# A change to a kernel

A Trainium2 kernel in raw Bass. Each change is traced through the code before it is run; then its result is given, and at the end why.

## The inputs

From the reference program:

~~~python
kernel_name = 'mk_xattn_ffn_d2_seqx_r8_035b3a'
~~~

The reference program's inputs, by name, type and shape:

~~~text
x: float32 [8, 256, 128]
ctx_1024: float32 [8, 256, 128]
mask_1x1xSxS2_ik0: int32 [1, 1, 256, 256]
L0_xattn_wq_w: float32 [128, 128]
L0_xattn_wq_b: float32 [128]
L0_xattn_wk_w: float32 [128, 128]
L0_xattn_wk_b: float32 [128]
L0_xattn_wv_w: float32 [128, 128]
L0_xattn_wv_b: float32 [128]
L0_xattn_out_w: float32 [128, 128]
L0_xattn_out_b: float32 [128]
L0_ffn_router_w: float32 [128, 8]
L0_ffn_router_b: float32 [8]
L0_ffn_w1: float32 [8, 128, 512]
L0_ffn_b1: float32 [8, 512]
L0_ffn_w2: float32 [8, 512, 128]
L0_ffn_b2: float32 [8, 128]
L1_xattn_w_q: float32 [128, 128]
L1_xattn_b_q: float32 [128]
L1_xattn_w_k: float32 [128, 128]
L1_xattn_b_k: float32 [128]
L1_xattn_w_v: float32 [128, 128]
L1_xattn_b_v: float32 [128]
L1_xattn_w_o: float32 [128, 128]
L1_xattn_b_o: float32 [128]
L1_ffn_centroids: float32 [8, 128]
L1_ffn_ln_g: float32 [128]
L1_ffn_ln_b: float32 [128]
L1_ffn_w1: float32 [8, 128, 512]
L1_ffn_b1: float32 [8, 512]
L1_ffn_w2: float32 [8, 512, 128]
L1_ffn_b2: float32 [8, 128]
~~~

## The kernel

This version passes the check below. Parts that the changes do not touch are left out, as marked.

~~~python
from contextlib import ExitStack
import concourse.bass as bass
from concourse import mybir
F32 = mybir.dt.float32
BF16 = mybir.dt.bfloat16
I32 = mybir.dt.int32
ALU = mybir.AluOpType
ACT = mybir.ActivationFunctionType
AX = mybir.AxisListType
P = 128
B, S, D = 8, 256, 128
H, HD = 16, 8
NT = B * S // P
T = B * S
E = 8
CAP = T // E
F = 512
FC = F // P
PARTS = 3
PAIRS = PARTS * PARTS * HD
ROWS = PAIRS + PARTS
VW = HD + 1
CH = 512
NCH = T // CH
BIG = float(2 ** 47)
EPS = 1e-5
AUG = D + E
LOOK = [3, 3, 3, 3, 3, 1, 0, 0]
class Chain:
    def __init__(self, eng, sem):
        self.eng, self.sem, self.n = eng, sem, 0
    def link(self, ins):
        self.n += 1
        ins.then_inc(self.sem, 1)
        self.eng.wait_ge(self.sem, self.n)
class LoopChain:
    def __init__(self, eng, sem, it, per, start=0):
        self.eng, self.sem, self.it, self.per, self.n = eng, sem, it, per, start
    def link(self, ins):
        self.n += 1
        ins.then_inc(self.sem, 1)
        self.eng.wait_ge(self.sem, self.it * self.per + self.n)
def build(nc, a, out):
    ctx = ExitStack()
    with ctx:
        def sb(name, shape, dt=F32):
            return ctx.enter_context(nc.sbuf_tensor(name, shape, dt))
        def sem(name):
            return ctx.enter_context(nc.semaphore(name))
        def dram(name, shape, dt=F32):
            return nc.dram_tensor(name, shape, dt, kind="Internal").ap()
        ps = ctx.enter_context(nc.psum_tensor("ps", [P, 8, 512], F32))
        kimg = [dram(f"kimg{l}", [B * PARTS * HD, H * S], BF16) for l in range(2)]
        qimg = [dram(f"qimg{l}", [B * PARTS * HD, H * S], BF16) for l in range(2)]
# ... lines 55 to 58 left out
        identf = sb("identf", [P, P])
# ... lines 60 to 71 left out
        diag = sb("diag", [P, H, P], BF16)
        dist = sb("dist", [P, 2, S])
        maski = sb("maski", [P, 2, S], I32)
        mz = sb("mz", [P, 2, S])
# ... lines 76 to 78 left out
        bias = sb("bias", [P, 2, S], BF16)
# ... lines 80 to 83 left out
        on = sb("on", [P, NT, D])
# ... lines 85 to 89 left out
        v9 = [sb(f"v9_{l}", [P, NT, H, VW]) for l in range(2)]
        fbuf = sb("fbuf", [P, 2, CH])
        rbuf = sb("rbuf", [P, 2, CH])
        parts = sb("parts", [P, 3, PARTS, CH], BF16)
        qs = sb("qs", [P, 2, H * S], BF16)
        ks = sb("ks", [P, 2, H * S], BF16)
        pbuf = sb("pbuf", [P, 2, 1024])
        vb = sb("vb", [P, 2, 2 * H * VW])
        mx = sb("mx", [P, 2, 2 * H])
        m3 = sb("m3", [2 * H, 2, PARTS, P], BF16)
        mr = sb("mr", [2 * H, P])
        rec = sb("rec", [P, 2, 2 * H])
# ... lines 102 to 148 left out
        hb = pbuf[:].rearrange("p a (c s) -> p a c s", c=FC)
# ... lines 150 to 165 left out
        img_written = [sem(f"img_written{i}") for i in range(3)]
# ... lines 167 to 200 left out
        at = [{n: sem(f"{n}{l}") for n in
               ("stk00", "stk01", "stk10", "stk11", "vcopy", "mx_ps", "mx_red", "mxT", "mx_split",
                "mrow0", "mrow1", "st_ps", "exp_done", "pv_done", "o_norm", "own_split")}
              for l in range(2)]
        def dview(ap, i=None):
            return ap.rearrange("b s d -> (b s) d").rearrange("(i p) d -> p i d", p=P)
# ... lines 207 to 210 left out
        N_SMALL = 9 + 4 + 4
        block = ctx.enter_context(nc.Block())
        phases = {}
        def meet(eng):
            phases[eng] = phases.get(eng, 0) + 1
            eng.drain().then_inc(phase, 1)
            eng.wait_ge(phase, 5 * phases[eng])
        def bcast(ap, n):
            return ap.unsqueeze(0).to_broadcast([P, n])
        @block.sync
        def _(sp):
# ... lines 222 to 253 left out
            def write_images(first, imgs):
                for n in range(first, first + NCH * len(imgs)):
                    img = imgs[(n - first) // NCH]
                    c = n % NCH
                    sp.wait_ge(p3_ready, n + 1)
                    for bb in range(2):
                        for i in range(PARTS):
                            row = ((2 * c + bb) * PARTS + i) * HD
                            sp.dma_start(img[row:row + HD, :].rearrange("d (h s) -> h d s", h=H),
                                         parts[:, n % 3, i, bb * S:bb * S + S]
                                         ).then_inc(img_written[n % 3], 16)
                for n in range(first + NCH * len(imgs) - 3, first + NCH * len(imgs)):
                    sp.wait_ge(img_written[n % 3], 96 * (n // 3 + 1))
            def load_stack(l, b, par, half, it=None):
                cols = slice(half * 2048, half * 2048 + 2048)
                s = at[l][f"stk{par}{half}"]
                r0 = b * (PARTS * HD)
                for pa in range(PARTS):
                    rows = slice(pa * 24, pa * 24 + 24)
                    sp.dma_start(qs[rows, par, cols], qimg[l][bass.ds(r0, 24), cols]).then_inc(s, 16)
                    for pc in range(PARTS):
                        k0 = pa * 24 + pc * HD
                        sp.dma_start(ks[k0:k0 + HD, par, cols],
                                     kimg[l][bass.ds(r0 + pa * HD, HD), cols]).then_inc(s, 16)
            def max_rows(l, par):
                for i in range(PARTS):
                    sp.dma_start(qs[PAIRS + i:PAIRS + i + 1, par, :], m3[:, par, i, :]
                                 ).then_inc(at[l][f"mrow{par}"], 16)
            def attention(l):
                A = at[l]
                for b in range(2):
                    for half in range(2):
                        load_stack(l, b, b, half)
                sp.wait_ge(A["mx_split"], 1)
                max_rows(l, 0)
                with sp.Fori(0, B // 2 - 1) as it:
                    for par in range(2):
                        b = sp.snap(it * 2 + (par + 2))
                        v4 = sp.snap(it * 16 + (8 * par + 4))
                        v8 = sp.snap(it * 16 + (8 * par + 8))
                        vs = sp.snap(it * 2 + (par + 2))
                        sp.wait_ge(A["st_ps"], v4)
                        load_stack(l, b, par, 0)
                        sp.wait_ge(A["mx_split"], vs)
                        max_rows(l, 1 - par)
                        sp.wait_ge(A["st_ps"], v8)
                        load_stack(l, b, par, 1)
                sp.wait_ge(A["mx_split"], B)
                max_rows(l, 1)
# ... lines 303 to 336 left out
        def _(pe):
            ring = [0]
            def fill(instructions):
                n = ring[0]
                ring[0] += 1
                if n >= 6:
                    pe.wait_ge(drained, n - 5)
                for f in instructions:
                    last = f(ps[:, n % 6, :])
                last.then_inc(filled, 1)
            def tiles(src, lo_, n=4, width=P):
                return [lambda bank, j=j: pe.transpose(bank[:, j * P:j * P + P], src(lo_ + j), identf[:])
                        for j in range(n)]
            def project(w, srcT, c):
                return [lambda bank: pe.matmul(bank, wT[:, w, :], srcT[:, c * CH:c * CH + CH],
                                               start=True, stop=True)]
            def transpose_x():
                for c in range(4):
                    fill(tiles(lambda i: xn[:, i, 0:D], 4 * c))
# ... lines 356 to 393 left out
            def attention(l):
                A = at[l]
                def value(it, per, c):
                    return c if it is None else it * per + c
                def max_head(it, b2_, par, h):
                    m = 16 * b2_ + h
                    if it is not None or m >= 2:
                        pe.wait_ge(A["mx_red"], value(it, 32, m - 1))
                    if h % 8 == 0:
                        pe.wait_ge(A[f"stk{par}{h // 8}"], value(it, 192, 192 * (b2_ // 2 + 1)))
                    bank = ps[:, h % 2, :]
                    for st in range(2):
                        o = bank[:, st * S:st * S + S]
                        mm = pe.matmul(o, qs[0:PAIRS, par, h * S + st * P:h * S + st * P + P],
                                       ks[0:PAIRS, par, h * S:h * S + S], start=True, stop=l == 1)
                        if l == 0:
                            mm = pe.matmul(o, diag[:, h, :], bias[:, st, :], start=False, stop=True)
                    mm.then_inc(A["mx_ps"], 1)
                def scores(it, b2_, par, g):
                    u = 8 * b2_ + g
                    if it is not None or u >= 2:
                        pe.wait_ge(A["exp_done"], value(it, 16, u - 1))
                    if g == 0:
                        pe.wait_ge(A[f"mrow{par}"], value(it, 48, 48 * (b2_ // 2 + 1)))
                    for hh in range(2):
                        h = 2 * g + hh
                        for tt in range(2):
                            o = ps[:, 2 + 2 * (g % 2) + hh, tt * S:tt * S + S]
                            mm = pe.matmul(o, ks[0:ROWS, par, h * S + tt * P:h * S + tt * P + P],
                                           qs[0:ROWS, par, h * S:h * S + S], start=True, stop=l == 1)
                            if l == 0:
                                mm = pe.matmul(o, diag[:, h, :], biasT[:, tt, :], start=False, stop=True)
                    mm.then_inc(A["st_ps"], 1)
                def values(it, b2_, par, g):
                    u = 8 * b2_ + g
                    pe.wait_ge(A["exp_done"], value(it, 16, u + 1))
                    if g == 0:
                        pe.wait_ge(A["vcopy"], value(it, 2, b2_ + 1))
                        if it is not None or b2_ >= 2:
                            pe.wait_ge(A["o_norm"], value(it, 4, 2 * (b2_ - 1)))
                    for hh in range(2):
                        h = 2 * g + hh
                        for st in range(2):
                            for tt in range(2):
                                p0 = hh * 512 + tt * S + st * P
                                mm = pe.matmul(
                                    ps[:, 6 + par, (st * H + h) * VW:(st * H + h + 1) * VW],
                                    pbuf[:, g % 2, p0:p0 + P],
                                    vb[:, par, (tt * H + h) * VW:(tt * H + h + 1) * VW],
                                    start=tt == 0, stop=tt == 1)
                    mm.then_inc(A["pv_done"], 1)
                def turn_maxima(it, b2_, par):
                    pe.wait_ge(A["mx_red"], value(it, 32, 16 * (b2_ + 1)))
                    if it is not None or b2_ >= 2:
                        pe.wait_ge(A["mx_split"], value(it, 2, b2_ - 1))
                        pe.wait_ge(A["o_norm"], value(it, 4, 2 * (b2_ - 1)))
                    pe.transpose(ps[0:2 * H, 6 + par, 2 * H * VW:2 * H * VW + P], mx[:, par, :],
                                 identf[:]).then_inc(A["mxT"], 1)
                def batch(it, b2_, par, ahead):
                    h = 0
                    for g in range(H // 2):
                        if ahead:
                            for _ in range(LOOK[g]):
                                max_head(it, b2_ + 1, 1 - par, h)
                                h += 1
                        scores(it, b2_, par, g)
                        if ahead and g == 6:
                            turn_maxima(it, b2_ + 1, 1 - par)
                        if g >= 1:
                            values(it, b2_, par, g - 1)
                    values(it, b2_, par, H // 2 - 1)
                for h in range(H):
                    max_head(None, 0, 0, h)
                turn_maxima(None, 0, 0)
                batch(None, 0, 0, True)
                with pe.Fori(0, B // 2 - 1) as it:
                    batch(it, 1, 1, True)
                    batch(it, 2, 0, True)
                batch(None, B - 1, 1, False)
            def project_out(l):
                for c in range(4):
                    fill(tiles(lambda i: on[:, i, :], 4 * c))
                for c in range(4):
                    pe.wait_ge(drained, ring[0] - 3 + c)
                    if c >= 2:
                        pe.wait_ge(v_free, 8 + 4 * l + c - 1)
                    for j in range(4):
                        i = 4 * c + j
                        mm = pe.matmul(ps[:, 6 + c % 2, j * P:j * P + P], xT[:, i * P:i * P + P],
                                       wT[:, 4 * l + 3, :], start=True, stop=True)
                    mm.then_inc(out_full, 1)
# ... lines 485 to 503 left out
                def hidden(e):
                    n = 8 * l + e
                    pe.wait_ge(xg_ready, n + 1)
                    if e == 0:
                        pe.wait_ge(ld[f"ffn{l}"], [48, 32][l])
                    if n >= 2:
                        pe.wait_ge(h_ready, 4 * (n - 1))
                    for c in range(FC):
                        mm = pe.matmul(ps[:, 2 + 2 * (e % 2) + c // 2,
                                          (c % 2) * CAP:(c % 2) * CAP + CAP],
                                       w1[:, e, c * P:c * P + P], xg[:, e % 2, :],
                                       start=True, stop=True)
                        if c % 2 == 1:
                            mm.then_inc(h_full, 1)
# ... lines 518 to 586 left out
        def _(act):
# ... lines 588 to 598 left out
            def drain_x():
                for c in range(4):
                    drain(xT[:, c * CH:c * CH + CH]).then_inc(drained, 1)
# ... lines 602 to 625 left out
            def attention(l):
                A = at[l]
                scale = 1.0 if l == 0 else HD ** -0.5
                def pair(it, n):
                    act.wait_ge(A["st_ps"], n + 1 if it is None else it * 16 + (n + 1))
                    if it is not None or n >= 2:
                        act.wait_ge(A["pv_done"], n - 1 if it is None else it * 16 + (n - 1))
                    act.activation(pbuf[:, n % 2, :], ps[:, 2 + 2 * (n % 2):4 + 2 * (n % 2), :]
                                   .rearrange("p a b -> p (a b)"), ACT.Exp, bias=0.0, scale=scale
                                   ).then_inc(A["exp_done"], 1)
                for n in range(8):
                    pair(None, n)
                with act.Fori(0, B // 2 - 1) as it:
                    for n in range(8, 24):
                        pair(it, n)
                for n in range(8 * B - 8, 8 * B):
                    pair(None, n)
            def ffn(l):
                def hidden(e):
                    n = 8 * l + e
                    if n >= 2:
                        act.wait_ge(y_full, n - 1)
                    for c in range(FC):
                        act.wait_ge(h_full, 2 * n + c // 2 + 1)
                        act.activation(hb[:, e % 2, c, :],
                                       ps[:, 2 + 2 * (e % 2) + c // 2,
                                          (c % 2) * CAP:(c % 2) * CAP + CAP],
                                       [ACT.Relu, ACT.Gelu_apprx_tanh][l],
                                       bias=b1T[:, l, e * FC + c:e * FC + c + 1], scale=1.0
                                       ).then_inc(h_ready, 1)
                for e in range(E):
                    hidden(e)
# ... lines 658 to 686 left out
        def _(ve):
# ... lines 688 to 719 left out
            ve.wait_ge(ld["small"], 16 * N_SMALL)
# ... lines 721 to 752 left out
            def attention(l):
                A = at[l]
                def value(it, per, c):
                    return c if it is None else it * per + c
                def reduce_head(it, b2_, par, h):
                    ve.wait_ge(A["mx_ps"], value(it, 32, 16 * b2_ + h + 1))
                    ve.tensor_reduce(mx[:, par, 2 * h:2 * h + 2],
                                     ps[:, h % 2, :].rearrange("p (a b) -> p a b", a=2), AX.X,
                                     ALU.max, negate=True).then_inc(A["mx_red"], 1)
                def split_max(it, b2_, par):
                    ch = [4 * b2_]
                    def lk(ins):
                        ch[0] += 1
                        ins.then_inc(A["own_split"], 1)
                        ve.wait_ge(A["own_split"], value(it, 8, ch[0]))
                    src = ps[0:2 * H, 6 + par, 2 * H * VW:2 * H * VW + P]
                    ve.wait_ge(A["mxT"], value(it, 2, b2_ + 1))
                    if it is not None or b2_ >= 2:
                        ve.wait_ge(A[f"mrow{par}"], value(it, 48, 48 * (b2_ // 2)))
                    lk(ve.tensor_copy(m3[:, par, 0, :], src))
                    lk(ve.tensor_tensor(mr[:], src, m3[:, par, 0, :], ALU.subtract))
                    lk(ve.tensor_copy(m3[:, par, 1, :], mr[:]))
                    lk(ve.tensor_tensor(m3[:, par, 2, :], mr[:], m3[:, par, 1, :], ALU.subtract))
                    ve.sem_inc(A["mx_split"], 1)
                def normalise_rows(it, b2_, par):
                    ve.wait_ge(A["pv_done"], value(it, 16, 8 * (b2_ + 1)))
                    o = ps[:, 6 + par, 0:2 * H * VW].rearrange("p (i h d) -> p i h d", i=2, h=H)
                    r = rec[:, par, :].rearrange("p (i h) -> p i h", i=2)
                    if it is None:
                        dst = on[:, 2 * b2_:2 * b2_ + 2, :]
                    else:
                        dst = on[:, bass.ds(it * 4 + 2 * b2_, 2), :]
                    ins = ve.reciprocal(r, o[:, :, :, HD])
                    ins.then_inc(A["o_norm"], 1)
                    ve.wait_ge(A["o_norm"], value(it, 4, 2 * b2_ + 1))
                    ve.tensor_tensor(dst.rearrange("p i (h d) -> p i h d", h=H), o[:, :, :, 0:HD],
                                     r.unsqueeze(3).to_broadcast([P, 2, H, HD]), ALU.mult
                                     ).then_inc(A["o_norm"], 1)
                def batch(it, b2_, par, ahead):
                    if ahead:
                        for h in range(H):
                            reduce_head(it, b2_ + 1, 1 - par, h)
                        split_max(it, b2_ + 1, 1 - par)
                    normalise_rows(it, b2_, par)
                for h in range(H):
                    reduce_head(None, 0, 0, h)
                split_max(None, 0, 0)
                batch(None, 0, 0, True)
                with ve.Fori(0, B // 2 - 1) as it:
                    batch(it, 1, 1, True)
                    batch(it, 2, 0, True)
                batch(None, B - 1, 1, False)
            def project_out(l):
                for c in range(4):
                    ve.wait_ge(out_full, 4 * l + c + 1)
                    ve.tensor_tensor(x[:, 4 * c:4 * c + 4, :].rearrange("p a b -> p (a b)"),
                                     ps[:, 6 + c % 2, :],
                                     x[:, 4 * c:4 * c + 4, :].rearrange("p a b -> p (a b)"),
                                     ALU.add).then_inc(v_free, 1)
            def add_bias(l):
                ve.tensor_tensor(x[:], x[:], brow[:, 2 * l + 1, :].unsqueeze(1)
                                 .to_broadcast([P, NT, D]), ALU.add)
# ... lines 815 to 823 left out
            def search(link_, data, n_e, bits_, steps, l, tot, value):
                J = 2 ** bits_ - 1
# ... lines 826 to 890 left out
            def ffn(l):
                for e in range(E):
                    n = 8 * l + e
                    ve.wait_ge(xg_full, n + 1)
                    if n >= 2:
                        ve.wait_ge(h_full, 2 * (n - 1))
                    ve.tensor_copy(xg[:, e % 2, :], ps[:, e % 2, 0:CAP]).then_inc(xg_ready, 1)
                    if e >= 1:
                        finish(l, e - 1)
                finish(l, E - 1)
# ... lines 901 to 998 left out
        def _(gp):
# ... lines 1000 to 1027 left out
            def casts(first, count, l0q):
                for n in range(first, first + count):
                    gp.wait_ge(f_ready, n + 1)
                    if l0q:
                        gp.wait_ge(bias_ready, n - first + 1)
                    if n >= 3:
                        gp.wait_ge(img_written[n % 3], 96 * (n // 3))
                    gp.tensor_copy(parts[:, n % 3, 0, :], fbuf[:, n % 2, :]).then_inc(p1_ready, 1)
                    gp.wait_ge(r_ready, n + 1)
                    gp.tensor_copy(parts[:, n % 3, 1, :], rbuf[:, n % 2, :]).then_inc(p2_ready, 1)
            def attention(l):
                A = at[l]
                def copy(it, b2_, par):
                    if it is not None or b2_ >= 2:
                        gp.wait_ge(A["pv_done"], 8 * (b2_ - 1) if it is None
                                   else it * 16 + 8 * (b2_ - 1))
                    src = (v9[l][:, 2 * b2_:2 * b2_ + 2] if it is None
                           else v9[l][:, bass.ds(it * 4 + 2 * b2_, 2)])
                    gp.tensor_copy(vb[:, par, :].rearrange("p (i c) -> p i c", i=2),
                                   src.rearrange("p i h d -> p i (h d)")).then_inc(A["vcopy"], 1)
                copy(None, 0, 0)
                copy(None, 1, 1)
                with gp.Fori(0, B // 2 - 1) as it:
                    copy(it, 2, 0)
                    copy(it, 3, 1)
# ... lines 1053 to 1094 left out
_INPUTS = None
def kernel(**inputs):
    import numpy as np
    import concourse.bacc as bacc
    from concourse.bass_utils import run_bass_kernel_spmd
    nc = bacc.Bacc("TRN2", target_bir_lowering=False, num_devices=1)
    arrays, aps = {}, {}
    for name, value in inputs.items():
        v = np.ascontiguousarray(value)
        arrays["in_" + name] = v
        aps[name] = nc.dram_tensor("in_" + name, v.shape, mybir.dt.from_np(v.dtype),
                                   kind="ExternalInput").ap()
    out = nc.dram_tensor("out", (B, S, D), F32, kind="ExternalOutput").ap()
    build(nc, aps, out)
    r = run_bass_kernel_spmd(nc, [arrays], core_ids=[0])
    return r.results[0]["out"]
~~~

## The check

Each version is built for the chip and then run in the instruction-level simulator with its race detector on. The run must end, and the outputs must be finite and agree with the reference within bounds. A version can fail by a data race, a semaphore race, a deadlock, NaN or inf, wrong values, a read of memory that it has not written, or a refusal by the build. The simulator fills memory that was never written with NaN and refuses most reads of bytes that still belong to an earlier tile.

## Change 1, to the kernel above

~~~diff
--- before.py
+++ after.py
@@ -25,7 +25,11 @@
 BIG = float(2 ** 47)
 EPS = 1e-5
 AUG = D + E
-LOOK = [3, 3, 3, 3, 3, 1, 0, 0]
+UH = H // 2
+UNITS = 2 * B
+PAIRS_N = UNITS * UH // 2
+QUADS = PAIRS_N // 2
+VP = 32
 class Chain:
     def __init__(self, eng, sem):
         self.eng, self.sem, self.n = eng, sem, 0
@@ -50,7 +54,7 @@
         def dram(name, shape, dt=F32):
             return nc.dram_tensor(name, shape, dt, kind="Internal").ap()
         ps = ctx.enter_context(nc.psum_tensor("ps", [P, 8, 512], F32))
-        kimg = [dram(f"kimg{l}", [B * PARTS * HD, H * S], BF16) for l in range(2)]
+        kimg = [dram(f"kimg{l}", [B * PAIRS, H * S], BF16) for l in range(2)]
         qimg = [dram(f"qimg{l}", [B * PARTS * HD, H * S], BF16) for l in range(2)]
         xaug = dram("xaug", [T, AUG])
         acc = dram("acc", [T, D])
@@ -70,9 +74,6 @@
         seg = sb("seg", [P, 2 * E, NT])
         ebase = sb("ebase", [P, E])
         diag = sb("diag", [P, H, P], BF16)
-        dist = sb("dist", [P, 2, S])
-        maski = sb("maski", [P, 2, S], I32)
-        mz = sb("mz", [P, 2, S])
         rv = sb("rv", [P, 2])
         rvrep = sb("rvrep", [P, 2, P], BF16)
         rvrow = sb("rvrow", [P, 2, S])
@@ -88,17 +89,23 @@
         bcol = sb("bcol", [P, 4])
         brow = sb("brow", [P, 4, P])
         v9 = [sb(f"v9_{l}", [P, NT, H, VW]) for l in range(2)]
-        fbuf = sb("fbuf", [P, 2, CH])
-        rbuf = sb("rbuf", [P, 2, CH])
         parts = sb("parts", [P, 3, PARTS, CH], BF16)
         qs = sb("qs", [P, 2, H * S], BF16)
         ks = sb("ks", [P, 2, H * S], BF16)
-        pbuf = sb("pbuf", [P, 2, 1024])
-        vb = sb("vb", [P, 2, 2 * H * VW])
-        mx = sb("mx", [P, 2, 2 * H])
-        m3 = sb("m3", [2 * H, 2, PARTS, P], BF16)
-        mr = sb("mr", [2 * H, P])
-        rec = sb("rec", [P, 2, 2 * H])
+        pbuf = sb("pbuf", [P, 4, 1024])
+        flat_pb = pbuf[:].rearrange("p a b -> p (a b)")
+        fbuf = flat_pb[:, 0:2 * CH].rearrange("p (a b) -> p a b", a=2)
+        rbuf = flat_pb[:, 2 * CH:4 * CH].rearrange("p (a b) -> p a b", a=2)
+        flat_qs = qs[:].rearrange("p a b -> p (a b)")
+        dist = flat_qs[:, 0:1024].bitcast(F32).rearrange("p (a b) -> p a b", a=2)
+        maski = flat_qs[:, 1024:2048].bitcast(I32).rearrange("p (a b) -> p a b", a=2)
+        mz = flat_qs[:, 2048:3072].bitcast(F32).rearrange("p (a b) -> p a b", a=2)
+        vb = sb("vb", [P, 2, 2, H, VP])
+        mx = sb("mx", [P, 2, 2 * UH])
+        m3 = sb("m3", [2 * UH, 2, PARTS, P], BF16)
+        mr = sb("mr", [2 * UH, P])
+        ob = sb("ob", [P, 2, S])
+        rec = sb("rec", [P, 2, 8])
         stats = sb("stats", [P, NT, 6])
         mv = sb("mv", [P, NT, 2])
         ve_ = sb("ve_", [P, NT])
@@ -146,7 +153,7 @@
         gt = ks[:].rearrange("p a b -> p (a b)")[:, 0:4 * E * AUG].bitcast(F32).rearrange(
             "p (c d) -> p c d", d=AUG)
         xg = sb("xg", [P, 2, CAP])
-        hb = pbuf[:].rearrange("p a (c s) -> p a c s", c=FC)
+        hb = pbuf[:, 0:2, :].rearrange("p a (c s) -> p a c s", c=FC)
         yb = cT[:].rearrange("p (c d) -> p c d", d=D)
         ld = {n: sem("ld_" + n) for n in ("ctx", "x", "w", "small", "ffn0", "ffn1")}
         pool_const = sem("pool_const")
@@ -199,8 +206,9 @@
         out_ready = sem("out_ready")
         stored = sem("stored")
         at = [{n: sem(f"{n}{l}") for n in
-               ("stk00", "stk01", "stk10", "stk11", "vcopy", "mx_ps", "mx_red", "mxT", "mx_split",
-                "mrow0", "mrow1", "st_ps", "exp_done", "pv_done", "o_norm", "own_split")}
+               ("stk0", "stk1", "stk2", "stk3", "mrow0", "mrow1", "mrow2", "mrow3", "vcopy", "mx_ps",
+                "mx_red", "mxT", "mx_split", "st_ps", "exp_done", "pv_done", "o_out", "oT", "o_rec",
+                "o_norm", "own_split")}
               for l in range(2)]
         def dview(ap, i=None):
             return ap.rearrange("b s d -> (b s) d").rearrange("(i p) d -> p i d", p=P)
@@ -254,52 +262,58 @@
             def write_images(first, imgs):
                 for n in range(first, first + NCH * len(imgs)):
                     img = imgs[(n - first) // NCH]
-                    c = n % NCH
                     sp.wait_ge(p3_ready, n + 1)
                     for bb in range(2):
-                        for i in range(PARTS):
-                            row = ((2 * c + bb) * PARTS + i) * HD
-                            sp.dma_start(img[row:row + HD, :].rearrange("d (h s) -> h d s", h=H),
-                                         parts[:, n % 3, i, bb * S:bb * S + S]
-                                         ).then_inc(img_written[n % 3], 16)
+                        b = 2 * (n % NCH) + bb
+                        cols = slice(bb * S, bb * S + S)
+                        if img in kimg:
+                            for i in range(PARTS):
+                                row = b * PAIRS + i * PARTS * HD
+                                sp.dma_start(img[row:row + PARTS * HD, :]
+                                             .rearrange("r (h s) -> h r s", h=H),
+                                             parts[:, n % 3, i, cols].unsqueeze(1)
+                                             .to_broadcast([P, PARTS, S])
+                                             ).then_inc(img_written[n % 3], 16)
+                        else:
+                            row = b * PARTS * HD
+                            sp.dma_start(img[row:row + PARTS * HD, :].rearrange("r (h s) -> h r s", h=H),
+                                         parts[:, n % 3, :, cols]).then_inc(img_written[n % 3], 16)
                 for n in range(first + NCH * len(imgs) - 3, first + NCH * len(imgs)):
-                    sp.wait_ge(img_written[n % 3], 96 * (n // 3 + 1))
-            def load_stack(l, b, par, half, it=None):
-                cols = slice(half * 2048, half * 2048 + 2048)
-                s = at[l][f"stk{par}{half}"]
-                r0 = b * (PARTS * HD)
+                    sp.wait_ge(img_written[n % 3], WRITTEN[n])
+            def load_stack(l, b, slot):
+                par, half = slot // 2, slot % 2
+                cols = slice(half * UH * S, (half + 1) * UH * S)
+                s = at[l][f"stk{slot}"]
+                sp.dma_start(ks[0:PAIRS, par, cols], kimg[l][bass.ds(b * PAIRS, PAIRS), cols]
+                             ).then_inc(s, 16)
                 for pa in range(PARTS):
-                    rows = slice(pa * 24, pa * 24 + 24)
-                    sp.dma_start(qs[rows, par, cols], qimg[l][bass.ds(r0, 24), cols]).then_inc(s, 16)
-                    for pc in range(PARTS):
-                        k0 = pa * 24 + pc * HD
-                        sp.dma_start(ks[k0:k0 + HD, par, cols],
-                                     kimg[l][bass.ds(r0 + pa * HD, HD), cols]).then_inc(s, 16)
-            def max_rows(l, par):
+                    sp.dma_start(qs[pa * 24:pa * 24 + 24, par, cols],
+                                 qimg[l][bass.ds(b * (PARTS * HD), PARTS * HD), cols]).then_inc(s, 16)
+            def max_rows(l, slot):
+                par, half = slot // 2, slot % 2
+                cols = slice(half * UH * S, (half + 1) * UH * S)
                 for i in range(PARTS):
-                    sp.dma_start(qs[PAIRS + i:PAIRS + i + 1, par, :], m3[:, par, i, :]
-                                 ).then_inc(at[l][f"mrow{par}"], 16)
+                    sp.dma_start(qs[PAIRS + i:PAIRS + i + 1, par, cols], m3[:, slot % 2, i, :]
+                                 ).then_inc(at[l][f"mrow{slot}"], 16)
             def attention(l):
                 A = at[l]
-                for b in range(2):
-                    for half in range(2):
-                        load_stack(l, b, b, half)
-                sp.wait_ge(A["mx_split"], 1)
-                max_rows(l, 0)
-                with sp.Fori(0, B // 2 - 1) as it:
-                    for par in range(2):
-                        b = sp.snap(it * 2 + (par + 2))
-                        v4 = sp.snap(it * 16 + (8 * par + 4))
-                        v8 = sp.snap(it * 16 + (8 * par + 8))
-                        vs = sp.snap(it * 2 + (par + 2))
-                        sp.wait_ge(A["st_ps"], v4)
-                        load_stack(l, b, par, 0)
-                        sp.wait_ge(A["mx_split"], vs)
-                        max_rows(l, 1 - par)
-                        sp.wait_ge(A["st_ps"], v8)
-                        load_stack(l, b, par, 1)
-                sp.wait_ge(A["mx_split"], B)
-                max_rows(l, 1)
+                for w in range(4):
+                    load_stack(l, w // 2, w)
+                for w in range(2):
+                    sp.wait_ge(A["mx_split"], w + 1)
+                    max_rows(l, w)
+                with sp.Fori(0, UNITS // 4 - 1) as it:
+                    for w in range(4):
+                        b = sp.snap(it * 2 + (w // 2 + 2))
+                        used = sp.snap(it * 16 + 4 * (w + 1))
+                        split = sp.snap(it * 4 + (w + 3))
+                        sp.wait_ge(A["st_ps"], used)
+                        load_stack(l, b, w)
+                        sp.wait_ge(A["mx_split"], split)
+                        max_rows(l, (w + 2) % 4)
+                for w in range(UNITS - 2, UNITS):
+                    sp.wait_ge(A["mx_split"], w + 1)
+                    max_rows(l, w % 4)
             write_images(0, [kimg[0], kimg[1], qimg[0]])
             meet(sp)
             attention(0)
@@ -395,81 +409,94 @@
                 A = at[l]
                 def value(it, per, c):
                     return c if it is None else it * per + c
-                def max_head(it, b2_, par, h):
-                    m = 16 * b2_ + h
+                def max_head(it, w, h):
+                    m, slot = UH * w + h, w % 4
                     if it is not None or m >= 2:
                         pe.wait_ge(A["mx_red"], value(it, 32, m - 1))
-                    if h % 8 == 0:
-                        pe.wait_ge(A[f"stk{par}{h // 8}"], value(it, 192, 192 * (b2_ // 2 + 1)))
-                    bank = ps[:, h % 2, :]
+                    if h == 0:
+                        pe.wait_ge(A[f"stk{slot}"], value(it, 64, 64 * (w // 4 + 1)))
+                    c0 = (slot % 2 * UH + h) * S
                     for st in range(2):
-                        o = bank[:, st * S:st * S + S]
-                        mm = pe.matmul(o, qs[0:PAIRS, par, h * S + st * P:h * S + st * P + P],
-                                       ks[0:PAIRS, par, h * S:h * S + S], start=True, stop=l == 1)
+                        o = ps[:, h % 2, st * S:st * S + S]
+                        mm = pe.matmul(o, qs[0:PAIRS, slot // 2, c0 + st * P:c0 + st * P + P],
+                                       ks[0:PAIRS, slot // 2, c0:c0 + S], start=True, stop=l == 1)
                         if l == 0:
-                            mm = pe.matmul(o, diag[:, h, :], bias[:, st, :], start=False, stop=True)
+                            mm = pe.matmul(o, diag[:, slot % 2 * UH + h, :], bias[:, st, :],
+                                           start=False, stop=True)
                     mm.then_inc(A["mx_ps"], 1)
-                def scores(it, b2_, par, g):
-                    u = 8 * b2_ + g
+                def scores(it, u):
+                    w, g = u // 4, u % 4
+                    slot = w % 4
                     if it is not None or u >= 2:
                         pe.wait_ge(A["exp_done"], value(it, 16, u - 1))
                     if g == 0:
-                        pe.wait_ge(A[f"mrow{par}"], value(it, 48, 48 * (b2_ // 2 + 1)))
+                        pe.wait_ge(A[f"mrow{slot}"], value(it, 48, 48 * (w // 4 + 1)))
                     for hh in range(2):
-                        h = 2 * g + hh
+                        h = slot % 2 * UH + 2 * g + hh
                         for tt in range(2):
-                            o = ps[:, 2 + 2 * (g % 2) + hh, tt * S:tt * S + S]
-                            mm = pe.matmul(o, ks[0:ROWS, par, h * S + tt * P:h * S + tt * P + P],
-                                           qs[0:ROWS, par, h * S:h * S + S], start=True, stop=l == 1)
+                            o = ps[:, 2 + 2 * (u % 2) + hh, tt * S:tt * S + S]
+                            mm = pe.matmul(o, ks[0:ROWS, slot // 2, h * S + tt * P:h * S + tt * P + P],
+                                           qs[0:ROWS, slot // 2, h * S:h * S + S],
+                                           start=True, stop=l == 1)
                             if l == 0:
                                 mm = pe.matmul(o, diag[:, h, :], biasT[:, tt, :], start=False, stop=True)
                     mm.then_inc(A["st_ps"], 1)
-                def values(it, b2_, par, g):
-                    u = 8 * b2_ + g
-                    pe.wait_ge(A["exp_done"], value(it, 16, u + 1))
-                    if g == 0:
-                        pe.wait_ge(A["vcopy"], value(it, 2, b2_ + 1))
-                        if it is not None or b2_ >= 2:
-                            pe.wait_ge(A["o_norm"], value(it, 4, 2 * (b2_ - 1)))
-                    for hh in range(2):
-                        h = 2 * g + hh
-                        for st in range(2):
-                            for tt in range(2):
-                                p0 = hh * 512 + tt * S + st * P
-                                mm = pe.matmul(
-                                    ps[:, 6 + par, (st * H + h) * VW:(st * H + h + 1) * VW],
-                                    pbuf[:, g % 2, p0:p0 + P],
-                                    vb[:, par, (tt * H + h) * VW:(tt * H + h + 1) * VW],
-                                    start=tt == 0, stop=tt == 1)
+                def values(it, q):
+                    b, par = q // 4, q // 4 % 2
+                    pe.wait_ge(A["exp_done"], value(it, 16, 2 * q + 2))
+                    if q % 4 == 0:
+                        pe.wait_ge(A["vcopy"], value(it, 2, b + 1))
+                    if it is not None or q >= 1:
+                        pe.wait_ge(A["o_out"], value(it, 8, q))
+                    for tt in range(2):
+                        for j in range(4):
+                            p0 = j % 2 * 512 + tt * S
+                            mm = pe.matmul(ps[VP * j:VP * j + VP, 6, 0:S],
+                                           vb[:, par, tt, q % 4 * 4 + j, :],
+                                           pbuf[:, (2 * q + j // 2) % 4, p0:p0 + S],
+                                           start=tt == 0, stop=tt == 1, tile_position=(0, VP * j))
                     mm.then_inc(A["pv_done"], 1)
-                def turn_maxima(it, b2_, par):
-                    pe.wait_ge(A["mx_red"], value(it, 32, 16 * (b2_ + 1)))
-                    if it is not None or b2_ >= 2:
-                        pe.wait_ge(A["mx_split"], value(it, 2, b2_ - 1))
-                        pe.wait_ge(A["o_norm"], value(it, 4, 2 * (b2_ - 1)))
-                    pe.transpose(ps[0:2 * H, 6 + par, 2 * H * VW:2 * H * VW + P], mx[:, par, :],
-                                 identf[:]).then_inc(A["mxT"], 1)
-                def batch(it, b2_, par, ahead):
-                    h = 0
-                    for g in range(H // 2):
-                        if ahead:
-                            for _ in range(LOOK[g]):
-                                max_head(it, b2_ + 1, 1 - par, h)
-                                h += 1
-                        scores(it, b2_, par, g)
-                        if ahead and g == 6:
-                            turn_maxima(it, b2_ + 1, 1 - par)
-                        if g >= 1:
-                            values(it, b2_, par, g - 1)
-                    values(it, b2_, par, H // 2 - 1)
-                for h in range(H):
-                    max_head(None, 0, 0, h)
-                turn_maxima(None, 0, 0)
-                batch(None, 0, 0, True)
-                with pe.Fori(0, B // 2 - 1) as it:
-                    batch(it, 1, 1, True)
-                    batch(it, 2, 0, True)
-                batch(None, B - 1, 1, False)
+                def turn_quad(it, q, turned):
+                    pe.wait_ge(A["o_out"], value(it, 8, q + 1))
+                    if it is not None or q >= 1:
+                        pe.wait_ge(A["o_norm"], value(it, 8, q))
+                    pe.wait_ge(A["mx_split"], value(it, 4, turned))
+                    for st in range(2):
+                        mm = pe.transpose(ps[:, 7, st * P:st * P + P], ob[:, q % 2, st * P:st * P + P],
+                                          identf[:])
+                    mm.then_inc(A["oT"], 1)
+                def turn_maxima(it, w):
+                    pe.wait_ge(A["mx_red"], value(it, 32, UH * (w + 1)))
+                    if it is not None or w >= 1:
+                        pe.wait_ge(A["mx_split"], value(it, 4, w))
+                    if it is not None or w >= 2:
+                        pe.wait_ge(A["o_norm"], value(it, 8, 2 * w - 3))
+                    pe.transpose(ps[0:2 * UH, 7, 2 * P:3 * P], mx[:, w % 2, :], identf[:]
+                                 ).then_inc(A["mxT"], 1)
+                def step(it, u):
+                    w, g = u // 4, u % 4
+                    if w + 2 < UNITS:
+                        max_head(it, w + 2, 2 * g)
+                        max_head(it, w + 2, 2 * g + 1)
+                    if u < PAIRS_N:
+                        scores(it, u)
+                    if u % 2 == 0 and u >= 4:
+                        turn_quad(it, (u - 4) // 2, min(w + 1 + g // 2, UNITS))
+                    if g == 1 and w >= 1 and w + 1 < UNITS:
+                        turn_maxima(it, w + 1)
+                    if u % 2 == 1 and u >= 3:
+                        values(it, (u - 3) // 2)
+                for w in range(2):
+                    for h in range(UH):
+                        max_head(None, w, h)
+                    turn_maxima(None, w)
+                for u in range(8):
+                    step(None, u)
+                with pe.Fori(0, UNITS // 4 - 1) as it:
+                    for u in range(8, 24):
+                        step(it, u)
+                for u in range(PAIRS_N - 8, PAIRS_N + 3):
+                    step(None, u)
             def project_out(l):
                 for c in range(4):
                     fill(tiles(lambda i: on[:, i, :], 4 * c))
@@ -626,20 +653,29 @@
             def attention(l):
                 A = at[l]
                 scale = 1.0 if l == 0 else HD ** -0.5
-                def pair(it, n):
-                    act.wait_ge(A["st_ps"], n + 1 if it is None else it * 16 + (n + 1))
-                    if it is not None or n >= 2:
-                        act.wait_ge(A["pv_done"], n - 1 if it is None else it * 16 + (n - 1))
-                    act.activation(pbuf[:, n % 2, :], ps[:, 2 + 2 * (n % 2):4 + 2 * (n % 2), :]
-                                   .rearrange("p a b -> p (a b)"), ACT.Exp, bias=0.0, scale=scale
-                                   ).then_inc(A["exp_done"], 1)
-                for n in range(8):
-                    pair(None, n)
-                with act.Fori(0, B // 2 - 1) as it:
-                    for n in range(8, 24):
-                        pair(it, n)
-                for n in range(8 * B - 8, 8 * B):
-                    pair(None, n)
+                def step(it, u):
+                    def value(per, c):
+                        return c if it is None else it * per + c
+                    if u < PAIRS_N:
+                        act.wait_ge(A["st_ps"], value(16, u + 1))
+                        if it is not None or u >= 4:
+                            act.wait_ge(A["pv_done"], value(8, (u - 4) // 2 + 1))
+                        b0 = 2 + 2 * (u % 2)
+                        act.activation(pbuf[:, u % 4, :], ps[:, b0:b0 + 2, :].rearrange("p a b -> p (a b)"),
+                                       ACT.Exp, bias=0.0, scale=scale).then_inc(A["exp_done"], 1)
+                    if u % 2 == 1 and u >= 3:
+                        q = (u - 3) // 2
+                        act.wait_ge(A["pv_done"], value(8, q + 1))
+                        if it is not None or q >= 2:
+                            act.wait_ge(A["oT"], value(8, q - 1))
+                        act.copy(ob[:, q % 2, :], ps[:, 6, 0:S]).then_inc(A["o_out"], 1)
+                for u in range(8):
+                    step(None, u)
+                with act.Fori(0, UNITS // 4 - 1) as it:
+                    for u in range(8, 24):
+                        step(it, u)
+                for u in range(PAIRS_N - 8, PAIRS_N + 3):
+                    step(None, u)
             def ffn(l):
                 def hidden(e):
                     n = 8 * l + e
@@ -717,6 +753,7 @@
                 ve.tensor_tensor(parts[:, n % 3, 2, :], r, parts[:, n % 3, 1, :], ALU.subtract
                                  ).then_inc(p3_ready, 1)
             ve.memset(ks[64:96, :, :], 1.0)
+            ve.memset(vb[:], 0.0)
             ve.wait_ge(ld["small"], 16 * N_SMALL)
             ve.wait_ge(pool_const, 1)
             link(ve.tensor_scalar(mz[:], maski[:], 0, None, ALU.is_equal))
@@ -754,54 +791,58 @@
                 A = at[l]
                 def value(it, per, c):
                     return c if it is None else it * per + c
-                def reduce_head(it, b2_, par, h):
-                    ve.wait_ge(A["mx_ps"], value(it, 32, 16 * b2_ + h + 1))
-                    ve.tensor_reduce(mx[:, par, 2 * h:2 * h + 2],
+                def reduce_head(it, w, h):
+                    ve.wait_ge(A["mx_ps"], value(it, 32, UH * w + h + 1))
+                    ve.tensor_reduce(mx[:, w % 2, 2 * h:2 * h + 2],
                                      ps[:, h % 2, :].rearrange("p (a b) -> p a b", a=2), AX.X,
                                      ALU.max, negate=True).then_inc(A["mx_red"], 1)
-                def split_max(it, b2_, par):
-                    ch = [4 * b2_]
+                def split_max(it, w):
+                    done = [4 * w]
                     def lk(ins):
-                        ch[0] += 1
+                        done[0] += 1
                         ins.then_inc(A["own_split"], 1)
-                        ve.wait_ge(A["own_split"], value(it, 8, ch[0]))
-                    src = ps[0:2 * H, 6 + par, 2 * H * VW:2 * H * VW + P]
-                    ve.wait_ge(A["mxT"], value(it, 2, b2_ + 1))
-                    if it is not None or b2_ >= 2:
-                        ve.wait_ge(A[f"mrow{par}"], value(it, 48, 48 * (b2_ // 2)))
-                    lk(ve.tensor_copy(m3[:, par, 0, :], src))
-                    lk(ve.tensor_tensor(mr[:], src, m3[:, par, 0, :], ALU.subtract))
-                    lk(ve.tensor_copy(m3[:, par, 1, :], mr[:]))
-                    lk(ve.tensor_tensor(m3[:, par, 2, :], mr[:], m3[:, par, 1, :], ALU.subtract))
+                        ve.wait_ge(A["own_split"], value(it, 16, done[0]))
+                    src = ps[0:2 * UH, 7, 2 * P:3 * P]
+                    ve.wait_ge(A["mxT"], value(it, 4, w + 1))
+                    if it is not None or w >= 2:
+                        ve.wait_ge(A[f"mrow{(w - 2) % 4}"], value(it, 48, 48 * ((w - 2) // 4 + 1)))
+                    lk(ve.tensor_copy(m3[:, w % 2, 0, :], src))
+                    lk(ve.tensor_tensor(mr[:], src, m3[:, w % 2, 0, :], ALU.subtract))
+                    lk(ve.tensor_copy(m3[:, w % 2, 1, :], mr[:]))
+                    lk(ve.tensor_tensor(m3[:, w % 2, 2, :], mr[:], m3[:, w % 2, 1, :], ALU.subtract))
                     ve.sem_inc(A["mx_split"], 1)
-                def normalise_rows(it, b2_, par):
-                    ve.wait_ge(A["pv_done"], value(it, 16, 8 * (b2_ + 1)))
-                    o = ps[:, 6 + par, 0:2 * H * VW].rearrange("p (i h d) -> p i h d", i=2, h=H)
-                    r = rec[:, par, :].rearrange("p (i h) -> p i h", i=2)
-                    if it is None:
-                        dst = on[:, 2 * b2_:2 * b2_ + 2, :]
-                    else:
-                        dst = on[:, bass.ds(it * 4 + 2 * b2_, 2), :]
-                    ins = ve.reciprocal(r, o[:, :, :, HD])
-                    ins.then_inc(A["o_norm"], 1)
-                    ve.wait_ge(A["o_norm"], value(it, 4, 2 * b2_ + 1))
-                    ve.tensor_tensor(dst.rearrange("p i (h d) -> p i h d", h=H), o[:, :, :, 0:HD],
-                                     r.unsqueeze(3).to_broadcast([P, 2, H, HD]), ALU.mult
+                def normalise_quad(it, q):
+                    b, h0 = q // 4, q % 4 * 4 * HD
+                    ve.wait_ge(A["oT"], value(it, 8, q + 1))
+                    o = ps[:, 7, 0:2 * P].rearrange("p (i h d) -> p i h d", i=2, h=4)
+                    r = rec[:, q % 2, :].rearrange("p (i h) -> p i h", i=2)
+                    dst = (on[:, 2 * b:2 * b + 2, h0:h0 + 4 * HD] if it is None
+                           else on[:, bass.ds(it * 4 + 2 * b, 2), h0:h0 + 4 * HD])
+                    ve.reciprocal(r, o[:, :, :, HD]).then_inc(A["o_rec"], 1)
+                    ve.wait_ge(A["o_rec"], value(it, 8, q + 1))
+                    ve.tensor_tensor(dst.rearrange("p i (h d) -> p i h d", h=4), o[:, :, :, 0:HD],
+                                     r.unsqueeze(3).to_broadcast([P, 2, 4, HD]), ALU.mult
                                      ).then_inc(A["o_norm"], 1)
-                def batch(it, b2_, par, ahead):
-                    if ahead:
-                        for h in range(H):
-                            reduce_head(it, b2_ + 1, 1 - par, h)
-                        split_max(it, b2_ + 1, 1 - par)
-                    normalise_rows(it, b2_, par)
-                for h in range(H):
-                    reduce_head(None, 0, 0, h)
-                split_max(None, 0, 0)
-                batch(None, 0, 0, True)
-                with ve.Fori(0, B // 2 - 1) as it:
-                    batch(it, 1, 1, True)
-                    batch(it, 2, 0, True)
-                batch(None, B - 1, 1, False)
+                def step(it, u):
+                    w, g = u // 4, u % 4
+                    if w + 2 < UNITS:
+                        reduce_head(it, w + 2, 2 * g)
+                        reduce_head(it, w + 2, 2 * g + 1)
+                    if u % 2 == 0 and u >= 4:
+                        normalise_quad(it, (u - 4) // 2)
+                    if g == 1 and w >= 1 and w + 1 < UNITS:
+                        split_max(it, w + 1)
+                for w in range(2):
+                    for h in range(UH):
+                        reduce_head(None, w, h)
+                    split_max(None, w)
+                for u in range(8):
+                    step(None, u)
+                with ve.Fori(0, UNITS // 4 - 1) as it:
+                    for u in range(8, 24):
+                        step(it, u)
+                for u in range(PAIRS_N - 8, PAIRS_N + 3):
+                    step(None, u)
             def project_out(l):
                 for c in range(4):
                     ve.wait_ge(out_full, 4 * l + c + 1)
@@ -1031,25 +1072,24 @@
                     if l0q:
                         gp.wait_ge(bias_ready, n - first + 1)
                     if n >= 3:
-                        gp.wait_ge(img_written[n % 3], 96 * (n // 3))
+                        gp.wait_ge(img_written[n % 3], WRITTEN[n - 3])
                     gp.tensor_copy(parts[:, n % 3, 0, :], fbuf[:, n % 2, :]).then_inc(p1_ready, 1)
                     gp.wait_ge(r_ready, n + 1)
                     gp.tensor_copy(parts[:, n % 3, 1, :], rbuf[:, n % 2, :]).then_inc(p2_ready, 1)
             def attention(l):
                 A = at[l]
-                def copy(it, b2_, par):
-                    if it is not None or b2_ >= 2:
-                        gp.wait_ge(A["pv_done"], 8 * (b2_ - 1) if it is None
-                                   else it * 16 + 8 * (b2_ - 1))
-                    src = (v9[l][:, 2 * b2_:2 * b2_ + 2] if it is None
-                           else v9[l][:, bass.ds(it * 4 + 2 * b2_, 2)])
-                    gp.tensor_copy(vb[:, par, :].rearrange("p (i c) -> p i c", i=2),
-                                   src.rearrange("p i h d -> p i (h d)")).then_inc(A["vcopy"], 1)
-                copy(None, 0, 0)
-                copy(None, 1, 1)
+                def copy(it, b):
+                    par = b % 2
+                    if it is not None or b >= 2:
+                        gp.wait_ge(A["pv_done"], 4 * (b - 1) if it is None else it * 8 + 4 * (b - 1))
+                    src = (v9[l][:, 2 * b:2 * b + 2] if it is None
+                           else v9[l][:, bass.ds(it * 4 + 2 * b, 2)])
+                    gp.tensor_copy(vb[:, par, :, :, 0:VW], src).then_inc(A["vcopy"], 1)
+                copy(None, 0)
+                copy(None, 1)
                 with gp.Fori(0, B // 2 - 1) as it:
-                    copy(it, 2, 0)
-                    copy(it, 3, 1)
+                    copy(it, 2)
+                    copy(it, 3)
             casts(0, 8, False)
             casts(8, 4, True)
             meet(gp)
@@ -1092,6 +1132,7 @@
                                       bass.IndirectOffsetOnAxis(ap=placei[:, i:i + 1], axis=0)
                                       ).then_inc(y_back, 16)
 ROUTE1_LINKS = 54
+WRITTEN = [sum(16 * (6 if m < 2 * NCH else 2) for m in range(n % 3, n + 1, 3)) for n in range(4 * NCH)]
 _INPUTS = None
 def kernel(**inputs):
     import numpy as np
~~~

### Trace

1. Inventory, in the order of the diff.
- Constants: `UH`=8, `UNITS`=16, `PAIRS_N`=64, `QUADS`=32, `VP`=32. `LOOK` goes.
- `kimg` grows to 576 rows. `fbuf`/`rbuf` become views of `pbuf`; `dist`/`maski`/`mz` become views of `qs`. `pbuf` gets 4 slots; `vb`, `mx`, `m3`, `mr`, `rec` are reshaped; `ob` is new; `hb` uses `pbuf[:, 0:2]`.
- Semaphores become one `stk`/`mrow` per slot, plus `o_out`, `oT`, `o_rec`.
- SP: image writes, stack loads and max rows. PE: maxima, scores, values into bank 6, turns into bank 7. ACT: exp and a copy of bank 6.
- VE: `vb` memset, reduce, split, normalise. Pool: `WRITTEN` waits and the `vb` copy.

2. Space. Growth is `pbuf` 8192, `vb` 5888 (2304 to 8192) and `ob` 2048 bytes. Removed are 3×2048 + 2×4096 = 14336, `mx` 128 and `rec` 192. The net is +1472 bytes per partition. The full total cannot be formed, since allocations are left out.

3. Image layout. Does `[16,24,256]` against a `[128,3,256]` source scramble rows? The source order is h, d, pc, s; the destination order is h, r, s. So r = 3d+pc. A key row `i*24+3d+pc` holds part i of dimension d; a query row `3d+i` holds part i. The stack pairs K part pa with Q part pc for the same d in each row `pa*24+3d+pc`. All nine products appear once. The layout is consistent. The two sides have equal element counts and three dims each; the older DMA also had unlike shapes (`[16,8,256]` against `[128,256]`). Whether the builder needs a common four-dim form is not printed, so some risk stays. `img in kimg` finds identity for keys; a query AP differs.

4. Image counts. A key chunk increments by 6×16, a query chunk by 2×16. `WRITTEN[9]` = 3×96+32 = 320, the sum of n=0,3,6,9 on semaphore 0. Pool at n=12 waits `WRITTEN[9]`, and the increments of 12 follow its own cast. The list has 16 entries, for n = 0..15, and is a module global read only when `build` runs.

5. Aliases. `flat_qs[:, 0:1024]` bitcast gives 512 fp32 = 2×256, and likewise for the others. `qs` is first filled by `load_stack` after `meet`. `fbuf`+`rbuf` fill floats 0..2047, while exp writes come after `meet`. The left-out code, chunk, split_rest and ffn included, holds the remaining users; no printed line contradicts the sharing.

6. SP loop. Each load is 4 DMAs, 64 increments, matching `64 * (w // 4 + 1)`; each max row set gives 48. At it=0, w=0: `st_ps`≥4 frees unit 0, slot 0 takes batch 2, then `mx_split`≥3 sends unit 2. At it=1, w=2: `st_ps`≥28 covers units 0..6, batch 5 enters slot 2, and `mx_split`≥9 sends unit 8 to slot 0. At it=2, w=3: batch 7, `st_ps`≥48, `mx_split`≥14, unit 13. The tail sends 14 and 15. Rows 72..74 of slot 2 were last read by unit 10, covered by 48.

7. Can SP and PE wait on each other? SP needs `mx_split`≥3, from `turn_maxima(2)` at u=5; PE gets there with `mrow1` from the prologue. `max_head(4)` at u=8 needs `stk0`≥128, loaded after `st_ps`≥4; `scores(8)` needs `mrow2`, sent after split 3. At u=9 the turn of unit 3 feeds `mx_split`≥4, and slot 3 is ready for u=12. There is no cycle.

8. Bank 6. `values(0)` at u=3 needs `exp_done`≥2. ACT does exp(3), then waits `pv_done`≥1 and copies. `values(1)` at u=5 waits `o_out`≥1. A middle trip, it=1, local q=5: `exp_done`≥28, `o_out`≥13, global q=13. The last is q=31 at u=65, `exp_done`≥64. Exp(u) waits for quad (u-4)//2, the last reader of `pbuf[u%4]`. `ob[q%2]` waits `oT`≥q-1, which is turn q-2.

9. Operands of `values`: four outputs start at partitions 0, 32, 64, 96 with matching `tile_position`, K=128, M=32, N=256. Would `start` of one j clear another's sum? The Trainium skill's PSUM page puts the zero region at bank × written quadrants; each j owns one quadrant. They are column tiles of one row position, not different row tiles. The four tiles cover all 128 partitions that ACT reads; columns 9..31 of `vb` come from `ve.memset(vb[:], 0.0)`, before `meet`. So no unwritten bytes reach the transpose.

10. Bank 7 is shared by two PE writes and two VE reads. `turn_quad` waits `mx_split`≥`turned`: u=4 gives 2, u=6 gives 3 (unit 2 turned at u=5), u=8 gives 3, u=60 and later give 16. Each equals the maxima turned so far. It also waits `o_norm`≥q. `turn_maxima(w)` at u=4w-3 follows quads 0..2w-4, which is `o_norm`≥2w-3. For w=2 that is 1, after quad 0. PE never writes while VE reads.

11. VE order. At u=5, reduce (3,2),(3,3), then split 2, matching PE's order. Even steps normalise on both. `mx[:, w % 2]` is rewritten by unit w+2 only after `split_max(w)` met `mxT`. `m3[w%2]` waits for `mrow` of unit w-2: local w=6 uses slot 0 and 96, which is unit 4. `own_split` counts 16 per trip. `o_rec` orders the same-engine read of `rec`; the next quad's `oT` implies `o_norm` of the previous one, so reuse is ordered.

12. Values of the normalise. The transposed row is `(h, 32)` for two s blocks; column 8 is the sum from the value column and 0..7 the numerator. `h0 = q % 4 * 32` lands in `on` correctly. The max row layout `(2h+st)*128+p` equals `h*256+s` within the half.

13. Pool. `copy(it, 2)` waits `it*8+4`: at it=1, batch 4 waits 12, and batch 2's quads end at 12. `values` at local q=4 waits `vcopy`≥2it+2, as needed for batch 2it+1. `copy(it, 3)` at it=2 waits 24, covering batch 5 in the same `vb` half. No count is short.

14. Weighing. Every traced counter, bank handover and slot reuse closes. The riskiest new access is the PE write into bank 7 beside two VE readers, closed by `pe.wait_ge(A["mx_split"], value(it, 4, turned))` with the `o_norm` waits. What remains is builder acceptance of the reshaped image DMA and unseen alias users. The forecast is a pass.

Verdict before the run: it passes the check (chance of passing: 77 in 100).

### Result

The version passed the check.

## Why change 1 passed

A near version failed with a data race:

~~~text
PsumBankConflict: PSUM bank conflict (core 0): DVE READ(ps) and the earlier PE WRITE(ps) both use PSUM bank 7, partitions 0-31, and nothing orders them: the earlier instruction is PE instruction #250 and engine DVE is only synchronized with PE instructions through #249.
Prior Instruction I-826 :  PE Matmult wait:S[mx_split0]>=2 out=[dt.float32@ps_set+3840:[[4096, 16], [1, 128]]] in=[dt.float32@identf_set:[[128, 128], [1, 128]], dt.float32@mx_set:[[32, 128], [1, 16]]] start_tensor_calc=True stop_tensor_calc=True is_transpose=True tile_size=(128, 32) tile_position=(0, 0)  update:S[mxT0]++1
[cut]
~~~

From that version to this one:

~~~diff
--- before.py
+++ after.py
@@ -457,8 +457,9 @@
                                            start=tt == 0, stop=tt == 1, tile_position=(0, VP * j))
                     mm.then_inc(A["pv_done"], 1)
-                def turn_quad(it, q):
+                def turn_quad(it, q, turned):
                     pe.wait_ge(A["o_out"], value(it, 8, q + 1))
                     if it is not None or q >= 1:
                         pe.wait_ge(A["o_norm"], value(it, 8, q))
+                    pe.wait_ge(A["mx_split"], value(it, 4, turned))
                     for st in range(2):
                         mm = pe.transpose(ps[:, 7, st * P:st * P + P], ob[:, q % 2, st * P:st * P + P],
@@ -469,4 +470,6 @@
                     if it is not None or w >= 1:
                         pe.wait_ge(A["mx_split"], value(it, 4, w))
+                    if it is not None or w >= 2:
+                        pe.wait_ge(A["o_norm"], value(it, 8, 2 * w - 3))
                     pe.transpose(ps[0:2 * UH, 7, 2 * P:3 * P], mx[:, w % 2, :], identf[:]
                                  ).then_inc(A["mxT"], 1)
@@ -479,9 +482,9 @@
                         scores(it, u)
                     if u % 2 == 0 and u >= 4:
-                        turn_quad(it, (u - 4) // 2)
+                        turn_quad(it, (u - 4) // 2, min(w + 1 + g // 2, UNITS))
+                    if g == 1 and w >= 1 and w + 1 < UNITS:
+                        turn_maxima(it, w + 1)
                     if u % 2 == 1 and u >= 3:
                         values(it, (u - 3) // 2)
-                    if g == 0 and w >= 1 and w + 1 < UNITS:
-                        turn_maxima(it, w + 1)
                 for w in range(2):
                     for h in range(UH):
@@ -828,5 +831,5 @@
                     if u % 2 == 0 and u >= 4:
                         normalise_quad(it, (u - 4) // 2)
-                    if g == 0 and w >= 1 and w + 1 < UNITS:
+                    if g == 1 and w >= 1 and w + 1 < UNITS:
                         split_max(it, w + 1)
                 for w in range(2):
~~~

The easiest place to break is PSUM bank 7. PE writes it from `turn_quad` (columns 0 to 255) and `turn_maxima` (columns 256 to 383), and VE reads it in `normalise_quad` and `split_max`. Disjoint columns do not help: the Trainium skill's PSUM page makes any two engines on one bank × quadrant collide, and the message names bank 7, partitions 0-31.

In the near version `turn_maxima(it, w + 1)` waited for `mx_red` and `mx_split` only. The prior instruction waits `mx_split0>=2` and writes at 3840 = 7·512 + 256 over 16 partitions, so it is the turn of unit 2, in step u=4. VE was synchronized only through #249, likely the last transpose of quad 0, which increments `oT`. The reader is likely `normalise_quad` of quad 0.

Here `pe.wait_ge(A["o_norm"], value(it, 8, 2 * w - 3))` asks for 1 at w=2, so quad 0 is normalised before PE writes. The reverse pair, a quad turn against `split_max`, is held by `pe.wait_ge(A["mx_split"], value(it, 4, turned))`; no run shows that line missing alone (not run). The rule comes from the message and the skill page; the order comes from the code.

The trace in hindsight. The forecast was right. Step 10 decided it: it named both writers and the waits for both readers, and its counts recount correctly. `turn_maxima(w)` at u=4w-3 follows quads 0 to 2w-4, which gives 2w-3, and `turned` is 2, 3, 3 at u=4, 6, 8. Step 3 left open whether the builder takes the reshaped image DMA, and the pass settles that for build and simulator. Step 2 could form no full total; the build found space. Step 5 rested on left-out lines for the aliases of `pbuf` and `qs`; the detector reported nothing there, though the ordering remains unseen. The pass settles nothing about a chip.

To carry over. To carry over, when a change puts two PE outputs with separate completion semaphores into one PSUM bank × quadrant, check that each PE write is ordered against the VE reader of the other output as well as its own, even where the columns are disjoint.
